# A change to a kernel

A Trainium2 kernel in Tile for eight cores. Each change is traced through the code before it is run; then its result is given, and at the end why.

## The inputs

From the reference program:

~~~python
kernel_name = 'mk_prb_d1_jaxref_r4_488456'
_drawn_inputs = setup_float32
def setup_float32(seed: int=0):
    np.random.seed(seed)
    _w = jnp.asarray
    def _L0_attn_setup():
        import jax, jax.numpy as jnp
        import numpy as np
        B, L, D = (4, 1024, 256)
        LN_EPS = 1e-05
        SCAN_EPS = 1e-08
        key = jax.random.key(0)
        ks = jax.random.split(key, 5)
        s = 1.0 / np.sqrt(D)
        return {'X': jax.random.normal(ks[0], (B, L, D), dtype=jnp.float32), 'Wa': jax.random.normal(ks[1], (D, D), dtype=jnp.float32) * s, 'ba': jnp.zeros((D,), dtype=jnp.float32), 'Wb': jax.random.normal(ks[2], (D, D), dtype=jnp.float32) * s, 'bb': jnp.zeros((D,), dtype=jnp.float32), 'Wc': jax.random.normal(ks[3], (D, D), dtype=jnp.float32) * s, 'bc': jnp.zeros((D,), dtype=jnp.float32), 'gamma': jnp.ones((D,), dtype=jnp.float32), 'beta': jnp.zeros((D,), dtype=jnp.float32), 'h0': jax.random.normal(ks[4], (1, D), dtype=jnp.float32)}
    _L0_attn_in = _L0_attn_setup()
    def _L0_ffn_setup():
        import jax, jax.numpy as jnp
        import numpy as np
        EMB = 256
        FF = 4 * EMB
        def _ternary(w):
            scale = jnp.maximum(jnp.mean(jnp.abs(w)), 1e-08)
            w_t = jnp.clip(jnp.round(w / scale), -1.0, 1.0)
            return w + jax.lax.stop_gradient(w_t - w)
        key = jax.random.key(0)
        kx, k1, k2, kb1, kb2 = jax.random.split(key, 5)
        x = jax.random.normal(kx, (4, 512, EMB), dtype=jnp.float32)
        lim1 = 1.0 / np.sqrt(EMB)
        lim2 = 1.0 / np.sqrt(FF)
        W1 = jax.random.uniform(k1, (FF, EMB), jnp.float32, -lim1, lim1)
        b1 = jax.random.uniform(kb1, (FF,), jnp.float32, -lim1, lim1)
        W2 = jax.random.uniform(k2, (EMB, FF), jnp.float32, -lim2, lim2)
        b2 = jax.random.uniform(kb2, (EMB,), jnp.float32, -lim2, lim2)
        return {'x': x, 'W1': W1, 'b1': b1, 'W2': W2, 'b2': b2}
    _L0_ffn_in = _L0_ffn_setup()
    _d = {'L0_attn_X': _L0_attn_in['X'], 'L0_attn_Wa': _L0_attn_in['Wa'], 'L0_attn_ba': _L0_attn_in['ba'], 'L0_attn_Wb': _L0_attn_in['Wb'], 'L0_attn_bb': _L0_attn_in['bb'], 'L0_attn_Wc': _L0_attn_in['Wc'], 'L0_attn_bc': _L0_attn_in['bc'], 'L0_attn_gamma': _L0_attn_in['gamma'], 'L0_attn_beta': _L0_attn_in['beta'], 'L0_attn_h0': _L0_attn_in['h0'], 'L0_ffn_W1': _L0_ffn_in['W1'], 'L0_ffn_b1': _L0_ffn_in['b1'], 'L0_ffn_W2': _L0_ffn_in['W2'], 'L0_ffn_b2': _L0_ffn_in['b2']}
    _x0 = _d['L0_attn_X']
    _d['L0_attn_X'] = jax.random.normal(jax.random.fold_in(jax.random.key(0), 1), (4, 1024, 256), dtype=_x0.dtype)
    del _x0
    return _d
def setup_float32(seed=0):
    import zlib
    import numpy as np
    out = dict(_drawn_inputs(seed))
    spreads = {'L0_attn_ba': (0.0, 0.8),
     'L0_attn_bb': (0.0, 2.0),
     'L0_attn_bc': (0.0, 2.0),
     'L0_attn_gamma': (1.0, 0.6),
     'L0_attn_beta': (0.0, 0.8)}
    factors = {'L0_attn_Wa': 8.0,
     'L0_attn_Wb': 8.0,
     'L0_attn_Wc': 8.0,
     'L0_attn_h0': 39.373,
     'L0_ffn_b1': 24.272,
     'L0_ffn_b2': 64.0}
    for name, (base, spread) in spreads.items():
        noise = np.random.default_rng([zlib.crc32(name.encode()), seed]).standard_normal(out[name].shape)
        drawn = base * np.exp(spread * noise) if base else spread * noise
        out[name] = jnp.asarray(drawn.astype(out[name].dtype))
    for name, factor in factors.items():
        out[name] = (out[name] * factor).astype(out[name].dtype)
    return out
def setup_inputs():
    return {k: jnp.asarray(v).astype(jnp.bfloat16) for k, v in setup_float32(0).items()}
~~~

## The kernel

This version passes the check below.

~~~python
import math
import concourse.tile as tile
from concourse import masks, mybir
from concourse.replica_groups import get_cc_xor_peer_info
EPS = 1e-5
SCAN_EPS = 1e-8
HALF_NEG_LN_SCAN_EPS = -0.5 * math.log(SCAN_EPS)
ALL = ("core_a", "core_b", "hbm")
def input_shard_spec():
    return {
        "L0_attn_X": (("core_a", "core_b"), "hbm", None),
        "L0_attn_Wb": (ALL, None),
        "L0_attn_Wc": (ALL, None),
        "L0_ffn_W1": (ALL, None),
        "L0_ffn_W2": (None, ALL),
    }
def kernel(tc, ins, outs):
    nc = tc.nc
    dt = mybir.dt
    bf, f32, u16, i16 = dt.bfloat16, dt.float32, dt.uint16, dt.int16
    A = mybir.AluOpType
    AF = mybir.ActivationFunctionType
    AX = mybir.AxisListType
    ET = mybir.EngineType
    x_in = ins["L0_attn_X"]
    out = outs[0]
    with (
        tc.sbuf_pool(name="sb", bufs=1) as sb,
        tc.psum_pool(name="ps", bufs=1) as ps,
    ):
        every = sb.tile([128, 2, 4, 4, 256], bf, name="every")
        parts = sb.tile([128, 8, 4], f32, name="parts")
        wbc = sb.tile([128, 2, 2, 8, 32], bf, name="wbc")
        wall = [sb.tile([128, 8, 256], bf, name=f"wall{i}") for i in range(2)]
        cin = [sb.tile([128, 1], f32, name=f"cin{e}") for e in range(2)]
        hin = [sb.tile([128, 1], f32, name=f"hin{e}") for e in range(2)]
        remote = [t[:] for t in (every, parts, wbc, *wall, *cin, *hin)]
        with (
            tc.manual_schedule(engines={ET.PE, ET.DVE, ET.Activation, ET.Pool, ET.SP}),
            tc.collective(replica_groups=[list(range(8))], shared_outs=remote, sems=23) as cc,
        ):
            s_part, s_bc = cc.sems[0], cc.sems[1]
            s_w, s_c, s_h, s_out = cc.sems[2:4], cc.sems[4:6], cc.sems[6:8], cc.sems[11:23]
            s_sent, s_mine, s_fin = cc.sems[8:11]
            n_sent = nc.gpsimd.remote_dma_broadcast_local_sem_inc
            def to(arm, xor):
                pi = get_cc_xor_peer_info(arm.logical, xor)
                return dict(pid=pi.peer_pid, routing_id=pi.peer_routing_id, dma_engine_mask=pi.peer_dma_mask)
            def engines_to(arm, xor):
                return bin(get_cc_xor_peer_info(arm.logical, xor).peer_dma_mask).count("1")
            def engines_from(arm, xor):
                return bin(get_cc_xor_peer_info(arm.logical ^ xor, xor).peer_dma_mask).count("1")
            x = sb.tile([128, 4, 256], bf, name="x")
            xr = x_in[0].rearrange("(c p j) d -> c p j d", c=2, p=128)
            nc.sync.dma_start(out=x[:, 0:2, :], in_=xr[0])
            nc.scalar.dma_start(out=x[:, 2:4, :], in_=xr[1])
            wraw = sb.tile([128, 512], bf, name="wraw")
            nc.sync.dma_start(out=wraw[:, 0:256], in_=ins["L0_ffn_W1"][:, :])
            nc.scalar.dma_start(out=wraw[:, 256:512].rearrange("p (t f) -> p t f", t=2), in_=ins["L0_ffn_W2"].rearrange("(t p) f -> p t f", p=128))
            wna = sb.tile([128, 2, 256], bf, name="wna")
            nc.sync.dma_start(out=wna[:], in_=ins["L0_attn_Wa"].rearrange("(t p) d -> p t d", p=128))
            bcraw = sb.tile([64, 256], bf, name="bcraw")
            vA = sb.tile([6, 128], bf, name="vA")
            vB = sb.tile([12, 128], bf, name="vB")
            rows = sb.tile([1, 256], bf, name="rows")
            b2 = sb.tile([128, 256], bf, name="b2")
            def vec(eng, dst, name, row, n):
                src = ins[name]
                src = src[0] if len(src.shape) == 2 else src
                eng.dma_start(out=dst[row : row + n, :], in_=src.rearrange("(r c) -> r c", c=128))
            nc.sync.dma_start(out=bcraw[0:32, :], in_=ins["L0_attn_Wb"][:, :])
            nc.sync.dma_start(out=bcraw[32:64, :], in_=ins["L0_attn_Wc"][:, :])
            vec(nc.gpsimd, vA, "L0_attn_ba", 4, 2)
            vec(nc.sync, vA, "L0_attn_gamma", 0, 2)
            vec(nc.sync, vA, "L0_attn_beta", 2, 2)
            onesb = sb.tile([128, 128], bf, name="onesb")
            nc.vector.memset(onesb[:], 1.0)
            ident = sb.tile([128, 128], bf, name="ident")
            masks.make_identity(nc, ident[:])
            half = sb.tile([128, 128], bf, name="half")
            nc.gpsimd.tensor_scalar(out=half[:], in0=ident[:], scalar1=0.5, scalar2=None, op0=A.mult)
            mhalf = sb.tile([128, 1], f32, name="mhalf")
            nc.vector.memset(mhalf[:], -0.5)
            minus1 = sb.tile([128, 1], bf, name="minus1")
            nc.vector.memset(minus1[:], -1.0)
            ones = sb.tile([128, 128], f32, name="ones")
            nc.vector.memset(ones[:], 1.0)
            zeros = sb.tile([128, 512], f32, name="zeros")
            nc.vector.memset(zeros[:], 0.0)
            junk = sb.tile([128, 1], f32, name="junk")
            nc.scalar.activation(junk[:], mhalf[:], AF.Softplus)
            cc.wait_entry_barrier(synchronizes=remote)
            nc.sync.dma_start(out=rows[:], in_=ins["L0_attn_bb"].rearrange("(o d) -> o d", o=1))
            vec(nc.sync, vB, "L0_attn_h0", 0, 2)
            vec(nc.sync, vB, "L0_attn_bc", 2, 2)
            vec(nc.sync, vB, "L0_ffn_b1", 4, 8)
            nc.sync.dma_start(out=b2[:], in_=ins["L0_ffn_b2"].rearrange("(o d) -> o d", o=1).broadcast_to([128, 256]))
            def bank(i, shape, dtype, name):
                return ps.tile(shape, dtype, tag=f"b{i}", bufs=1, name=name)
            warm = bank(5, [128, 512], f32, "warm")
            def keep_warm(n):
                for _ in range(n):
                    nc.tensor.matmul(warm[:], lhsT=onesb[:], rhs=onesb[:, None, :].broadcast_to([128, 4, 128]), start=True, stop=True)
            keep_warm(7)
            st = sb.tile([128, 4, 6], f32, name="st")
            mv = sb.tile([128, 4, 2], f32, name="mv")
            vz = sb.tile([128, 4], f32, name="vz")
            vx = sb.tile([128, 4], f32, name="vx")
            rz = sb.tile([128, 4], f32, name="rz")
            rx = sb.tile([128, 4], f32, name="rx")
            z = [sb.tile([128, 256], bf, name=f"z{j}") for j in range(4)]
            xn = [sb.tile([128, 256], bf, name=f"xn{j}") for j in range(4)]
            r = [sb.tile([128, 2, 256], f32, name=f"r{c}") for c in range(2)]
            xb = [sb.tile([128, 2, 256], f32, name=f"xb{c}") for c in range(2)]
            def add_b2(c):
                for jj in range(2):
                    nc.gpsimd.tensor_tensor(out=xb[c][:, jj, :], in0=x[:, 2 * c + jj, :], in1=b2[:], op=A.add)
            def bn_stats(j):
                nc.vector.bn_stats(out=st[:, j, :], in_=x[:, j, :])
            def bn_aggr(j):
                nc.vector.bn_aggr(out=mv[:, j, :], in_=st[:, j : j + 1, :])
            def rsqrt(dst, v, j, n):
                sl = slice(j, j + n)
                nc.gpsimd.tensor_tensor(out=dst[:, sl], in0=v[:, sl], in1=mhalf[:].broadcast_to([128, n]), op=A.pow)
            def norm(eng, dst, j, rs):
                eng.tensor_scalar(out=dst[:], in0=x[:, j, :], scalar1=mv[:, j, 0:1], scalar2=rs[:, j : j + 1], op0=A.subtract, op1=A.mult)
            part = sb.tile([128, 4], f32, name="part")
            aw = sb.tile([128, 512], bf, name="aw")
            def var_z(j, n):
                sl = slice(j, j + n)
                nc.vector.tensor_scalar(out=vz[:, sl], in0=mv[:, sl, 1], scalar1=1.0 + EPS, scalar2=EPS * EPS, op0=A.mult, op1=A.add)
                rsqrt(rz, vz, j, n)
            bn_stats(0)
            bn_stats(1)
            bn_aggr(0)
            bn_aggr(1)
            bn_stats(2)
            var_z(0, 2)
            bn_stats(3)
            bn_aggr(2)
            bn_aggr(3)
            for i in range(2):
                sl = slice(256 * i, 256 * i + 256)
                nc.scalar.activation(aw[:, sl], wraw[:, sl], AF.Relu, scale=2.0, accum_out=part[:, i : i + 1])
            sums = bank(3, [128, 2], f32, "sums")
            for i in range(2):
                for k in range(2):
                    nc.tensor.matmul(sums[:, i : i + 1], lhsT=wraw[:, (2 * i + k) * 128 : (2 * i + k + 1) * 128], rhs=minus1[:], start=k == 0, stop=k == 1)
            nc.scalar.copy(part[:, 2:4], sums[:])
            cc.remote_dma_broadcast_einops(parts[:], part[:], remote_sem=s_part, repeat="R p f -> S p R f", local_sem=s_sent)
            var_z(2, 2)
            tw = bank(4, [128, 1024], bf, "tw")
            for k in range(4):
                nc.tensor.transpose(tw[:, k * 128 : (k + 1) * 128], wraw[:, k * 128 : (k + 1) * 128], ident[:])
            twa = bank(2, [128, 2, 256], bf, "twa")
            for k in range(2):
                for e in range(2):
                    nc.tensor.transpose(twa[:, k, e * 128 : (e + 1) * 128], wna[:, e, k * 128 : (k + 1) * 128], ident[:])
            waT = sb.tile([128, 2, 256], bf, name="waT")
            nc.scalar.copy(waT[:], twa[:])
            tz = {}
            def turn_z(j):
                c, jj = divmod(j, 2)
                for k in range(2):
                    if jj == 0:
                        tz[c, k] = bank(((6, 7), (3, 5))[c][k], [128, 256], bf, f"tz{c}{k}")
                    nc.tensor.transpose(tz[c, k][:, jj * 128 : (jj + 1) * 128], z[j][:, k * 128 : (k + 1) * 128], ident[:])
            tbc = bank(1, [128, 2, 64], bf, "tbc")
            for k in range(2):
                nc.tensor.transpose(tbc[:, k, :], bcraw[:, k * 128 : (k + 1) * 128], ident[0:64, 0:64])
            mbc = sb.tile([128, 2, 2, 32], bf, name="mbc")
            nc.scalar.copy(mbc[:].rearrange("p k w f -> p k (w f)"), tbc[:])
            norm(nc.vector, z[0], 0, rz)
            norm(nc.vector, z[1], 1, rz)
            nc.vector.tensor_scalar(out=vx[:], in0=mv[:, :, 1], scalar1=EPS, scalar2=None, op0=A.add)
            rsqrt(rx, vx, 0, 4)
            tvA = bank(0, [128, 6], bf, "tvA")
            nc.tensor.transpose(tvA[:], vA[:], ident[0:6, 0:6])
            vAT = sb.tile([128, 6], f32, name="vAT")
            nc.vector.tensor_copy(vAT[:], tvA[:])
            gam, bet, ba = vAT[:, 0:2], vAT[:, 2:4], vAT[:, 4:6]
            turn_z(0)
            turn_z(1)
            cc.wait_inc(s_part, 16, acquire=[parts[:]])
            tot = sb.tile([128, 2], f32, name="tot")
            sc = sb.tile([128, 2], f32, name="sc")
            inv = sb.tile([128, 2], f32, name="inv")
            total = tw[:, 512:576].bitcast(f32)
            nc.tensor.matmul(total, lhsT=ones[:], rhs=parts[:].rearrange("p r w -> p (r w)"), start=True, stop=True)
            onesr = onesb[0:1, None, :].broadcast_to([1, 4, 128])
            pb = [bank(2, [128, 512], f32, "pb0")]
            def add_bb(e):
                nc.tensor.matmul(pb[e][:], lhsT=rows[:, e * 128 : (e + 1) * 128], rhs=onesr, start=True, stop=False)
            add_bb(0)
            norm(nc.vector, z[2], 2, rz)
            norm(nc.vector, z[3], 3, rz)
            turn_z(2)
            turn_z(3)
            cc.remote_dma_broadcast_einops(wbc[:], mbc[:], remote_sem=s_bc, repeat="R p k w f -> S p k w R f", local_sem=s_sent)
            norm(nc.gpsimd, xn[0], 0, rx)
            norm(nc.gpsimd, xn[1], 1, rx)
            zT = [sb.tile([128, 512], bf, name=f"zT{k}") for k in range(2)]
            vBT = sb.tile([128, 12], f32, name="vBT")
            h0, bc, b1 = vBT[:, 0:2], vBT[:, 2:4], vBT[:, 4:12]
            bah = sb.tile([128, 2, 2], f32, name="bah")
            pa = [bank(e, [128, 512], f32, f"pa{e}") for e in range(2)]
            in_order = [t[:].rearrange("d (c j p) -> d c p j", c=2, j=2) for t in zT]
            def affine_z(c):
                sl = slice(256 * c, 256 * c + 256)
                nc.vector.tensor_scalar(out=zT[0][:, sl], in0=tz[c, 0][:], scalar1=gam[:, 0:1], scalar2=bet[:, 0:1], op0=A.mult, op1=A.add)
                nc.scalar.activation(zT[1][:, sl], tz[c, 1][:], AF.Identity, bias=bet[:, 1:2], scale=gam[:, 1:2])
            def project_a(c):
                for e in range(2):
                    for k in range(2):
                        nc.tensor.matmul(pa[e][:, 256 * c : 256 * c + 256], lhsT=waT[:, k, e * 128 : (e + 1) * 128], rhs=in_order[k][:, c], start=k == 0, stop=k == 1)
            nc.vector.tensor_reduce(out=tot[:], in_=total.rearrange("p (r g w) -> p w r g", g=2, w=2), op=A.add, axis=AX.XY)
            affine_z(0)
            nc.vector.tensor_scalar(out=sc[:], in0=tot[:], scalar1=1.0 / 262144.0, scalar2=1e-8, op0=A.mult, op1=A.max)
            nc.vector.tensor_scalar(out=bah[:, 0, :], in0=ba, scalar1=-1.0, scalar2=None, op0=A.mult)
            nc.vector.reciprocal(inv[:], sc[:])
            affine_z(1)
            project_a(0)
            project_a(1)
            pb.append(bank(3, [128, 512], f32, "pb1"))
            add_bb(1)
            tvB = bank(5, [128, 12], bf, "tvB")
            nc.tensor.transpose(tvB[:], vB[:], ident[0:12, 0:12])
            q = [sb.tile([128, 256], i16, name=f"q{i}") for i in range(2)]
            wt = [sb.tile([128, 256], bf, name=f"wt{i}") for i in range(2)]
            def send_w(i):
                cc.remote_dma_broadcast_einops(wall[i][:], wt[i][:], remote_sem=s_w[i], repeat="R p f -> S p R f", local_sem=s_sent)
            def scale_w(i):
                nc.vector.tensor_scalar(out=q[i][:], in0=tw[:, 256 * i : 256 * i + 256], scalar1=inv[:, i : i + 1], scalar2=1.0, op0=A.mult, op1=A.min)
            def clip_w(i):
                nc.vector.tensor_scalar(out=wt[i][:], in0=q[i][:], scalar1=-1.0, scalar2=None, op0=A.max)
            scale_w(0)
            norm(nc.vector, xn[2], 2, rx)
            clip_w(0)
            scale_w(1)
            norm(nc.vector, xn[3], 3, rx)
            clip_w(1)
            send_w(0)
            sp = [sb.tile([128, 512], f32, name=f"sp{e}") for e in range(2)]
            cs = [sb.tile([128, 512], f32, name=f"cs{e}") for e in range(2)]
            spsum = sb.tile([128, 1], f32, name="spsum")
            msg = sb.tile([128, 2], f32, name="msg")
            nc.scalar.activation(sp[0][:], pa[0][:], AF.Softplus, bias=bah[:, 0, 0:1], scale=-1.0)
            nc.scalar.activation(sp[1][:], pa[1][:], AF.Softplus, bias=bah[:, 0, 1:2], scale=-1.0, accum_out=spsum[:])
            nc.vector.tensor_tensor_scan(cs[0][:], sp[0][:], zeros[:], 0.0, A.add, A.add)
            for e, total_sp in ((1, spsum[:]), (0, cs[0][:, 511:512])):
                nc.gpsimd.tensor_scalar(out=msg[:, e : e + 1], in0=total_sp, scalar1=-0.5, scalar2=HALF_NEG_LN_SCAN_EPS, op0=A.mult, op1=A.add)
                for arm in tc.SwitchCoreId([ET.Pool], n=128):
                    if arm.logical % 2 == 0:
                        cc.remote_dma(cin[e][:], msg[:, e : e + 1], remote_sem=s_c[e], local_sem=s_mine, **to(arm, 1))
                        cc.wait_inc(s_mine, engines_to(arm, 1), acquire_for_writing=[msg[:, e : e + 1]])
                        nc.gpsimd.memset(cin[e][:], HALF_NEG_LN_SCAN_EPS)
                    else:
                        cc.wait_inc(s_c[e], engines_from(arm, 1), acquire=[cin[e][:]])
                        cc.wait_inc(s_h[e], engines_from(arm, 1), acquire=[hin[e][:]])
            nc.scalar.activation(junk[:], mhalf[:], AF.Gelu)
            cc.wait_inc(s_bc, 16, acquire=[wbc[:]])
            def project(w, t, e):
                for k in range(2):
                    nc.tensor.matmul(t[:], lhsT=wbc[:, k, w, 4 * e : 4 * e + 4, :].rearrange("p r f -> p (r f)"), rhs=in_order[k], start=k == 0 and w == 1, stop=k == 1)
                return t
            project(0, pb[0], 0)
            project(0, pb[1], 1)
            tx = bank(6, [128, 2, 512], bf, "tx")
            for j in range(4):
                for k in range(2):
                    nc.tensor.transpose(tx[:, k, j * 128 : (j + 1) * 128], xn[j][:, k * 128 : (k + 1) * 128], ident[:])
            pc = [project(1, bank(4, [128, 512], f32, "pc0"), 0)]
            xT = sb.tile([128, 2, 512], bf, name="xT")
            def evacuate_x(c):
                nc.vector.tensor_copy(xT[:, :, 256 * c : 256 * c + 256], tx[:, :, 256 * c : 256 * c + 256])
            nc.vector.tensor_copy(vBT[:], tvB[:])
            nc.vector.tensor_scalar(out=bah[:, 1, :], in0=ba, scalar1=0.5, scalar2=None, op0=A.mult)
            evacuate_x(0)
            nc.vector.tensor_tensor_scan(cs[1][:], sp[1][:], zeros[:], 0.0, A.add, A.add)
            send_w(1)
            for i in range(2):
                cc.wait_inc(s_w[i], 16, acquire=[wall[i][:]])
            hT = [sb.tile([128, 8, 256], bf, name=f"hT{c}") for c in range(2)]
            acc = {}
            ph = {}
            def alloc_ph(p):
                ph[p] = bank((7, 5, 0, 6, 2)[p], [128, 2, 256], f32, f"ph{p}") if p < 5 else ph[p - 5]
            def ffn1(p):
                c, g = divmod(p, 4)
                if p not in ph:
                    alloc_ph(p)
                for i in range(2):
                    for k in range(2):
                        nc.tensor.matmul(ph[p][:, i, :], lhsT=wall[0][:, 2 * g + i, k * 128 : (k + 1) * 128], rhs=xT[:, k, c * 256 : (c + 1) * 256], start=k == 0, stop=k == 1)
            def gelu(p):
                c, g = divmod(p, 4)
                for i in range(2):
                    f = 2 * g + i
                    nc.scalar.activation(hT[c][:, f, :], ph[p][:, i, :], AF.Gelu, bias=b1[:, f : f + 1])
            def alloc_acc():
                acc[0] = bank(3, [128, 2, 256], f32, "acc0")
                for jj in range(2):
                    acc[0, jj] = acc[0][:, jj, :]
                    acc[1, jj] = ph[3 + jj][:, 0, :]
            def ffn2(p, tiles=(0, 1)):
                c, g = divmod(p, 4)
                for i in range(2):
                    for jj in tiles:
                        nc.tensor.matmul(acc[c, jj], lhsT=hT[c][:, 2 * g + i, jj * 128 : (jj + 1) * 128], rhs=wall[1][:, 2 * g + i, :], start=g + i == 0 and (c, jj) != (0, 1), stop=False, skip_group_check=True)
            def add_y(c, tiles=(0, 1)):
                for e in range(2):
                    for jj in tiles:
                        nc.tensor.matmul(acc[c, jj][:, e * 128 : (e + 1) * 128], lhsT=y_sb[e][:, 256 * c : 256 * c + 256].rearrange("d (p j) -> d j p", j=2)[:, jj, :], rhs=half[:], start=False, stop=e == 1, skip_group_check=True)
            a_sb, w_sb, u_sb = {}, {}, {}
            def tanh_a(e):
                t = sb.tile([128, 512], f32, name=f"ta{e}")
                nc.scalar.activation(t[:], pa[e][:], AF.Tanh, bias=bah[:, 1, e : e + 1], scale=0.5)
                a_sb[e] = sb.tile([128, 512], f32, name=f"a{e}")
                nc.gpsimd.tensor_scalar(out=a_sb[e][:], in0=t[:], scalar1=0.5, scalar2=0.5, op0=A.mult, op1=A.add)
            def tanh_w(e):
                w_sb[e] = sb.tile([128, 512], f32, name=f"tw{e}")
                nc.scalar.activation(w_sb[e][:], cs[e][:], AF.Tanh, bias=cin[e][:], scale=-0.5)
            def residual(c):
                for jj in range(2):
                    j = 2 * c + jj
                    nc.gpsimd.tensor_tensor(out=r[c][:, jj, :], in0=xb[c][:, jj, :], in1=xn[j][:], op=A.add)
            def send_h(arm, e):
                cc.remote_dma(hin[e][:], h_sb[e][:, 511:512], remote_sem=s_h[e], local_sem=s_mine, **to(arm, 1))
                cc.wait_inc(s_mine, engines_to(arm, 1), acquire_for_writing=[h_sb[e][:]], block_collective=e == 1)
            def make_u(e):
                u_sb[e] = sb.tile([128, 512], f32, name=f"u{e}")
                nc.vector.scalar_tensor_tensor(out=u_sb[e][:], in0=w_sb[e][:], scalar=1.0, in1=pb[e][:], op0=A.add, op1=A.mult)
            h_sb = [sb.tile([128, 512], f32, name=f"h{e}") for e in range(2)]
            def scan_h(e, first, lo=0, hi=512):
                nc.vector.tensor_tensor_scan(h_sb[e][:, lo:hi], a_sb[e][:, lo:hi], u_sb[e][:, lo:hi], first, A.mult, A.add)
            y_sb = [sb.tile([128, 512], bf, name=f"y{e}") for e in range(2)]
            def make_y(c, e):
                sl = slice(256 * c, 256 * c + 256)
                nc.vector.scalar_tensor_tensor(out=y_sb[e][:, sl], in0=pc[e][:, sl], scalar=bc[:, e : e + 1], in1=h_sb[e][:, sl], op0=A.add, op1=A.mult)
            add_b2(0)
            tanh_a(0)
            tanh_w(0)
            tanh_w(1)
            tanh_a(1)
            for p in range(4):
                ffn1(p)
            evacuate_x(1)
            h2 = sb.tile([128, 2], f32, name="h2")
            nc.vector.tensor_scalar(out=h2[:], in0=h0, scalar1=2.0, scalar2=None, op0=A.mult)
            make_u(0)
            make_u(1)
            ffn1(4)
            pc.append(project(1, bank(1, [128, 512], f32, "pc1"), 1))
            for p in range(5, 8):
                alloc_ph(p)
            alloc_acc()
            fo = sb.tile([128, 4, 256], bf, name="fo")
            ov = out.rearrange("b (h c p j) d -> h c p b j d", h=2, c=2, p=128)
            pieces = ((0, (0, 1)), (1, (0,)), (1, (1,)))
            def finish(arm, i):
                c, tiles = pieces[i]
                rank = arm.logical % 8
                t0, t1 = tiles[0], tiles[-1] + 1
                sl = slice(2 * c + t0, 2 * c + t1)
                dst = fo[:, sl, :] if rank else every[:, 0, 0, sl, :]
                if c:
                    nc.vector.tensor_tensor(out=dst[:, 0, :], in0=acc[1, t0], in1=r[1][:, t0, :], op=A.add)
                else:
                    nc.vector.tensor_tensor(out=dst, in0=acc[0][:], in1=r[0][:], op=A.add)
                if rank:
                    cc.remote_dma(every[:, rank % 2, rank // 2, sl, :], dst, remote_sem=s_out[4 * i + 2 * (rank % 2) + rank // 4], local_sem=s_fin, **to(arm, rank))
                    cc.wait_inc(s_fin, engines_to(arm, rank), acquire_for_writing=[dst], block_collective=i == 2)
            near, far = (0, 1), (2, 3)
            def store(arm, i, h, bs):
                c, tiles = pieces[i]
                t0, t1 = tiles[0], tiles[-1] + 1
                sl = slice(2 * c + t0, 2 * c + t1)
                bsl = slice(bs[0], bs[-1] + 1)
                for group in (near, far):
                    senders = [b for b in bs if b in group and 2 * b + h]
                    if senders:
                        n = sum(engines_from(arm, 2 * b + h) for b in senders)
                        cc.wait_inc(s_out[4 * i + 2 * h + group[0] // 2], n, acquire=[every[:, h, b : b + 1, sl, :] for b in senders])
                src, dst = every[:, h, bsl, sl, :], ov[h, c][:, bsl, t0:t1, :]
                eng = (nc.sync, nc.gpsimd, nc.scalar)[i] if bs == far else nc.sync
                eng.dma_start(out=dst.rearrange("p b j d -> p b (j d)"), in_=src.rearrange("p b j d -> p b (j d)"))
            cc.wait_inc(s_sent, 4 * n_sent, acquire_for_writing=[part[:], mbc[:], wt[0][:], wt[1][:]], block_collective=True)
            for arm in tc.SwitchCoreId([ET.PE, ET.DVE, ET.Activation, ET.Pool, ET.SP], n=128):
                rank = arm.logical % 8
                even = rank % 2 == 0
                gelu(0)
                gelu(1)
                residual(0)
                ffn2(0)
                ffn1(5)
                ffn2(1)
                gelu(2)
                ffn2(2)
                gelu(3)
                gelu(4)
                ffn2(3)
                scan_h(0, h2[:, 0:1] if even else hin[0][:])
                if even:
                    send_h(arm, 0)
                    scan_h(1, h2[:, 1:2])
                    send_h(arm, 1)
                    make_y(0, 0)
                    make_y(0, 1)
                    add_y(0)
                    make_y(1, 0)
                    finish(arm, 0)
                    make_y(1, 1)
                    add_b2(1)
                    residual(1)
                else:
                    add_b2(1)
                    residual(1)
                gelu(5)
                ffn1(6)
                gelu(6)
                ffn1(7)
                gelu(7)
                if even:
                    ffn2(4)
                else:
                    ffn2(4, (0,))
                    scan_h(1, hin[1][:], 0, 256)
                    make_y(0, 0)
                    make_y(0, 1)
                    add_y(0)
                    scan_h(1, h_sb[1][:, 255:256], 256, 512)
                    finish(arm, 0)
                    make_y(1, 0)
                    make_y(1, 1)
                    ffn2(4, (1,))
                ffn2(5)
                ffn2(6)
                ffn2(7, (0,))
                add_y(1, (0,))
                finish(arm, 1)
                ffn2(7, (1,))
                add_y(1, (1,))
                finish(arm, 2)
                if rank == 0:
                    for i, h, bs in (
                        (0, 0, (0,)), (0, 0, (1,)), (0, 0, far), (0, 1, near), (0, 1, far),
                        (1, 0, near + far), (1, 1, near), (2, 0, near), (2, 1, near),
                        (1, 1, far), (2, 0, far), (2, 1, far),
                    ):
                        store(arm, i, h, bs)
~~~

## The check

Each version is built for the chip and then run in the instruction-level simulator with its race detector on. The run must end, and the outputs must be finite and agree with the reference within bounds. A version can fail by a data race, a semaphore race, a deadlock, NaN or inf, wrong values, a read of memory that it has not written, or a refusal by the build. The simulator fills memory that was never written with NaN and refuses most reads of bytes that still belong to an earlier tile. Tile gives a tile its slot at its first write; tiles of one tag take their slots in the order in which the code first writes them, while other ready work may be reordered; a deadlock over slots is found when the kernel is built. The race detector takes semaphore waits and drains, with what follows from them, as order. Queue order serves between TensorE's matmuls and transposes, except in the row-tile case below; on another engine it does not order a compute instruction's write after an earlier compute instruction's read, whatever the distance. It also counts as data races, when nothing orders them, two engines on one PSUM bank and 32-partition quadrant, reads included; two matmuls from different row tiles of one tiling mode into one bank and quadrant; and two Pool instructions in which different Q7 cores both read or both write the same 16 partitions, the cores being counted from each operand's start partition. A wait on an engine's compute instruction covers its earlier compute instructions. Most reads of SBUF or PSUM bytes last written under another tensor's name are refused, padding included.

## Change 1, to the kernel above

~~~diff
--- before.py
+++ after.py
@@ -112,8 +112,8 @@
             xn = [sb.tile([128, 256], bf, name=f"xn{j}") for j in range(4)]
             r = [sb.tile([128, 2, 256], f32, name=f"r{c}") for c in range(2)]
             xb = [sb.tile([128, 2, 256], f32, name=f"xb{c}") for c in range(2)]
-            def add_b2(c):
-                for jj in range(2):
+            def add_b2(c, tiles=(0, 1)):
+                for jj in tiles:
                     nc.gpsimd.tensor_tensor(out=xb[c][:, jj, :], in0=x[:, 2 * c + jj, :], in1=b2[:], op=A.add)
             def bn_stats(j):
                 nc.vector.bn_stats(out=st[:, j, :], in_=x[:, j, :])
@@ -298,7 +298,7 @@
                     f = 2 * g + i
                     nc.scalar.activation(hT[c][:, f, :], ph[p][:, i, :], AF.Gelu, bias=b1[:, f : f + 1])
             def alloc_acc():
-                acc[0] = bank(3, [128, 2, 256], f32, "acc0")
+                acc[0] = bank(1, [128, 2, 256], f32, "acc0")
                 for jj in range(2):
                     acc[0, jj] = acc[0][:, jj, :]
                     acc[1, jj] = ph[3 + jj][:, 0, :]
@@ -311,7 +311,7 @@
                 for e in range(2):
                     for jj in tiles:
                         nc.tensor.matmul(acc[c, jj][:, e * 128 : (e + 1) * 128], lhsT=y_sb[e][:, 256 * c : 256 * c + 256].rearrange("d (p j) -> d j p", j=2)[:, jj, :], rhs=half[:], start=False, stop=e == 1, skip_group_check=True)
-            a_sb, w_sb, u_sb = {}, {}, {}
+            a_sb, w_sb = {}, {}
             def tanh_a(e):
                 t = sb.tile([128, 512], f32, name=f"ta{e}")
                 nc.scalar.activation(t[:], pa[e][:], AF.Tanh, bias=bah[:, 1, e : e + 1], scale=0.5)
@@ -327,8 +327,8 @@
             def send_h(arm, e):
                 cc.remote_dma(hin[e][:], h_sb[e][:, 511:512], remote_sem=s_h[e], local_sem=s_mine, **to(arm, 1))
                 cc.wait_inc(s_mine, engines_to(arm, 1), acquire_for_writing=[h_sb[e][:]], block_collective=e == 1)
+            u_sb = [sb.tile([128, 512], f32, name=f"u{e}") for e in range(2)]
             def make_u(e):
-                u_sb[e] = sb.tile([128, 512], f32, name=f"u{e}")
                 nc.vector.scalar_tensor_tensor(out=u_sb[e][:], in0=w_sb[e][:], scalar=1.0, in1=pb[e][:], op0=A.add, op1=A.mult)
             h_sb = [sb.tile([128, 512], f32, name=f"h{e}") for e in range(2)]
             def scan_h(e, first, lo=0, hi=512):
@@ -337,20 +337,21 @@
             def make_y(c, e):
                 sl = slice(256 * c, 256 * c + 256)
                 nc.vector.scalar_tensor_tensor(out=y_sb[e][:, sl], in0=pc[e][:, sl], scalar=bc[:, e : e + 1], in1=h_sb[e][:, sl], op0=A.add, op1=A.mult)
-            add_b2(0)
+            add_b2(0, (0,))
+            tanh_w(0)
             tanh_a(0)
-            tanh_w(0)
+            add_b2(0, (1,))
             tanh_w(1)
             tanh_a(1)
-            for p in range(4):
+            for p in range(3):
                 ffn1(p)
-            evacuate_x(1)
+            pc.append(pb[1])
             h2 = sb.tile([128, 2], f32, name="h2")
             nc.vector.tensor_scalar(out=h2[:], in0=h0, scalar1=2.0, scalar2=None, op0=A.mult)
             make_u(0)
-            make_u(1)
+            evacuate_x(1)
+            ffn1(3)
             ffn1(4)
-            pc.append(project(1, bank(1, [128, 512], f32, "pc1"), 1))
             for p in range(5, 8):
                 alloc_ph(p)
             alloc_acc()
@@ -391,17 +392,20 @@
                 gelu(0)
                 gelu(1)
                 residual(0)
+                if even:
+                    scan_h(0, h2[:, 0:1])
+                    send_h(arm, 0)
+                make_u(1)
                 ffn2(0)
                 ffn1(5)
+                project(1, pb[1], 1)
                 ffn2(1)
                 gelu(2)
                 ffn2(2)
                 gelu(3)
                 gelu(4)
                 ffn2(3)
-                scan_h(0, h2[:, 0:1] if even else hin[0][:])
                 if even:
-                    send_h(arm, 0)
                     scan_h(1, h2[:, 1:2])
                     send_h(arm, 1)
                     make_y(0, 0)
@@ -413,6 +417,8 @@
                     add_b2(1)
                     residual(1)
                 else:
+                    scan_h(0, hin[0][:])
+                    make_y(0, 0)
                     add_b2(1)
                     residual(1)
                 gelu(5)
@@ -425,7 +431,6 @@
                 else:
                     ffn2(4, (0,))
                     scan_h(1, hin[1][:], 0, 256)
-                    make_y(0, 0)
                     make_y(0, 1)
                     add_y(0)
                     scan_h(1, h_sb[1][:, 255:256], 256, 512)
~~~

### Trace

1. Hunks, in order.
 - `add_b2(c, tiles=(0, 1))`: Pool writes to `xb[c][:, jj, :]` can be split by tile.
 - `acc[0] = bank(1, ...)`: tag b3 becomes b1; shape is still [128, 2, 256] f32, 2 KiB per partition, one bank.
 - `u_sb` becomes a list of two tiles named ahead of `make_u`; the dict goes.
 - Before the switch: `add_b2(0)` is split in two, `tanh_w(0)` precedes `tanh_a(0)`, and `ffn1` runs for p = 0, 1, 2 and then 3 and 4 after `evacuate_x(1)`. `pc.append(pb[1])` replaces a new tile pc1 in bank 1, and `make_u(1)` and the w=1, e=1 projection leave.
 - In the arms: on even cores `scan_h(0)` and `send_h(arm, 0)` come first. On all cores `make_u(1)` follows, and `project(1, pb[1], 1)` sits after `ffn1(5)`.
 - Odd cores run `scan_h(0, hin[0][:])` and `make_y(0, 0)` before `add_b2(1)`, and the later `make_y(0, 0)` is removed.

2. `add_b2`. The calls are (0, (0,)), (0, (1,)) and, in the arms, `add_b2(1)` with both tiles. `xb[0][:, 0, :]` and `xb[0][:, 1, :]` are both written before `residual(0)` reads them. Operands are bf16 and f32 SBUF at partition 0, so each Q7 core works on its own 16 partitions. Between the two calls Pool runs only `a_sb[0]` of `tanh_a(0)`, on other bytes. All four slices keep a writer.

3. Tag b1. First writes in order were tbc, pa1, pc1; they are now tbc, pa1, acc0. Could acc0 land on pa1 while pa1 is still read? pa1's readers are the `sp[1]` softplus and `tanh_a(1)`, both ScalarE and both before the switch. The first write of acc0 is `ffn2(0)` in an arm, so its slot depends on accessors that all lie ahead. Neither reader needs anything from `ffn2(0)`, so the slot wait has no cycle.

4. Accumulation bits in bank 1. `ffn2(0)` with i=0 issues jj=0 with start true, then jj=1 with start false. The Trainium skill's PSUM page says the first flag clears bits over the whole 2 KiB bank in the written quadrants, after which an unflagged matmul overwrites. Output M is 128, so all four quadrants are cleared. jj=1 therefore overwrites pa1's leftovers, and i=1, g=1..3 and `add_y(0)` accumulate. No other start goes to bank 1 in between: `ffn1(5)` writes bank 7, and the new projection writes bank 3.

5. Tag b3. The sequence is sums, tz10, pb1, and nothing follows. pb1 therefore stays live through the arms, and pc[1] is pb1 under its own name; no tile takes its bytes before `make_y` reads them.

6. Contents of pb1. `add_bb(1)` starts the group and `project(0, pb[1], 1)` stops it at k=1. Does the w=1 projection add onto the old sum? `start=k == 0 and w == 1` is true at k=0, so it overwrites all 512 columns, and k=1 adds. The value equals the former pc1: same `wbc[:, k, 1, 4:8, :]` and same `in_order[k]`, both still unmodified.

7. Is the old pb1 needed after that overwrite? Its only reader is `u_sb[1] = (w_sb[1] + 1) * pb[1]`. In code order `make_u(1)` precedes `project(1, pb[1], 1)` in both kinds of arm, so the tracked write-after-read makes TensorE wait for VectorE. Then `make_y(0, 1)` and `make_y(1, 1)`, later in code, read pc[1] after the matmuls. Each of these access pairs on bank 3 is between two engines on one tile, so it is ordered. On odd cores `make_y(0, 0)` reads pc0 in bank 4, which was projected long before.

8. Tag order for `ph`. The banks are 7, 5, 0, 6, 2. ph2 (bank 0) follows pa0, last read by `tanh_a(0)`. ph3 (bank 6) follows tx, whose last read, `evacuate_x(1)`, now comes ahead of `ffn1(3)`. ph4 (bank 2) follows pb0, read by `make_u(0)`. `ffn1(4)` reads `xT[:, k, 256:512]`, written by `evacuate_x(1)`. `ffn1(0..3)` needs only columns 0..255, from `evacuate_x(0)`.

9. A cycle before the switch? ScalarE order is tanh_w(0), tanh_a(0), tanh_w(1), tanh_a(1). tanh_w(0) needs `cs[0]` and `cin[0]`; the even core's message comes from its own softplus and scan, not from the odd core's later work. VectorE's `make_u(0)` waits for tanh_w(0), then `evacuate_x(1)` runs, then TensorE's `ffn1(3)`. TensorE at `ffn1(2)` waits for tanh_a(0) only. All edges run forward.

10. Cycle in the arms, even core. VectorE: scan_h(0), make_u(1), scan_h(1), make_y. TensorE: ffn2(0), ffn1(5), project, ffn2(1..3). The projection waits for make_u(1), which needs w_sb[1] and pb1 only. `scan_h(0)` needs a_sb[0], u_sb[0] and h2, all before the switch. `u_sb[1]` is written by `make_u(1)` before `scan_h(1)` reads it.

11. Odd core. VectorE: make_u(1), scan_h(0, hin[0]), make_y(0, 0), then later scan_h(1, hin[1]). hin[0] depends on the even core's scan_h(0), which is now earlier and needs nothing that odd produces after its own scan. make_u(1) lies ahead of the hin wait, so the projection is not held by the peer. The removed `make_y(0, 0)` has its replacement before `add_y(0)`, so y_sb[0] columns 0..255 are written once and in time.

12. Semaphores. `send_h(arm, 0)` still pairs one remote DMA with one `wait_inc(s_mine, engines_to(arm, 1))`, and `send_h(arm, 1)` still follows it with its `block_collective`. On Pool the order remains residual(0), send 0, send 1, add_b2(1), residual(1); no Pool instruction moved across a send. s_h[0] and s_h[1] are distinct and their counts are unchanged. How `wait_inc` is lowered is not printed, but nothing here changes its order relative to another s_mine user.

13. Operand legality. `make_u(1)` and `make_y` each have one PSUM tensor input. Every VectorE operand starts at partition 0, so no quadrant mismatch arises. SBUF: `u0` and `u1` have the same names and size as before, so there is no growth. PSUM loses one tile.

14. Weighing. No fault was found. The riskiest access is `project(1, pb[1], 1)` overwriting a bank VectorE reads; it is closed by `make_u(1)` standing earlier in both arms and by `start=k == 0 and w == 1`. The acc0 move is closed by pa1's readers all lying before the switch. The forecast is a pass.

Verdict before the run: it passes the check (chance of passing: 88 in 100).

### Result

The version passed the check.

## Why change 1 passed

A near version deadlocked:

~~~text
concourse.bass_interp.DeadlockException: Deadlock detected!
Tile acc0_1025 (needed by I-1035, InstMatmult from kernel.py::309) is waiting for a slot of tag 'b3' of pool 'ps' (bufs=1); all of that tag's slots are held by pb1_277.
If the tiles on a line above must be live at the same time, raise bufs= for their tag or give some of them another tag.
Core 0, ins I-1036, InstMatmult from kernel.py::309 deadlocked waiting for instruction I-1035, InstMatmult from kernel.py::309 to start in instruction I-1036
Core 0, ins I-1037, InstMatmult from kernel.py::309 deadlocked waiting for instruction I-1036, InstMatmult from kernel.py::309 to start in instruction I-1037
[cut]
~~~

From that version to this one:

~~~diff
--- before.py
+++ after.py
@@ -299,5 +299,5 @@
                     nc.scalar.activation(hT[c][:, f, :], ph[p][:, i, :], AF.Gelu, bias=b1[:, f : f + 1])
             def alloc_acc():
-                acc[0] = bank(3, [128, 2, 256], f32, "acc0")
+                acc[0] = bank(1, [128, 2, 256], f32, "acc0")
                 for jj in range(2):
                     acc[0, jj] = acc[0][:, jj, :]
@@ -346,5 +346,5 @@
             for p in range(3):
                 ffn1(p)
-            pc.append(project(1, bank(1, [128, 512], f32, "pc1"), 1))
+            pc.append(pb[1])
             h2 = sb.tile([128, 2], f32, name="h2")
             nc.vector.tensor_scalar(out=h2[:], in0=h0, scalar1=2.0, scalar2=None, op0=A.mult)
@@ -393,6 +393,11 @@
                 gelu(1)
                 residual(0)
+                if even:
+                    scan_h(0, h2[:, 0:1])
+                    send_h(arm, 0)
+                make_u(1)
                 ffn2(0)
                 ffn1(5)
+                project(1, pb[1], 1)
                 ffn2(1)
                 gelu(2)
@@ -402,7 +407,4 @@
                 ffn2(3)
                 if even:
-                    scan_h(0, h2[:, 0:1])
-                    send_h(arm, 0)
-                    make_u(1)
                     scan_h(1, h2[:, 1:2])
                     send_h(arm, 1)
@@ -416,5 +418,4 @@
                     residual(1)
                 else:
-                    make_u(1)
                     scan_h(0, hin[0][:])
                     make_y(0, 0)
~~~

The easiest break was the slot under `acc0`. Its first write is `ffn2(0)` inside an arm, and with `bufs=1` it must wait until every reader of the tag's earlier tile is done. Here `acc[0] = bank(1, ...)` follows pa1, whose last readers are the softplus into `sp[1]` and `tanh_a(1)`, both before the switch, so that slot is free.

The near version kept `acc[0] = bank(3, ...)`, which follows pb1, while `make_u(1)`, pb1's last reader, stood in the arms after `ffn2(3)` in code order. The message names exactly this: `acc0_1025` waits for tag 'b3', held by `pb1_277`. Why a VectorE read needing only pre-switch data could not run first is not named; likely the release of a tile read in the arms comes only after accesses that follow the waiting matmul, in that arm or in later ones.

The original kernel also had acc0 on bank 3; there `make_u(1)` stood before the switch.

Giving b1 to acc0 displaces pc1, so the w=1 projection reuses pb1. That is sound because `make_u(1)` precedes `project(1, pb[1], 1)` in every arm, and `start=k == 0 and w == 1` overwrites the old sum. The rule deciding the case, one slot per tag held until all accessors finish, comes from the message and Tile's release rule.

On a chip. No chip run of this version is shown, and a pass in the simulator leaves that open.

The trace in hindsight. Step 3 decided it: acc0 follows pa1, and both pa1 readers lie ahead of the switch. Steps 5 to 7 close the other half, the reuse of pb1 as pc[1]. 

Step 12 left the lowering of `wait_inc` open. By default it executes nothing; the even arm's `block_collective=e == 1` makes the second a Pool wait. The order there is unchanged. The pass settles, for the build and simulator, that the moved `make_u(1)`, the earlier `scan_h(0)` and the slot chain of bank 1 make no cycle.

To carry over. When a PSUM tile's last read moves into switch arms, check which tile takes that tag next and whether its first write stands in the arms too; with `bufs=1`, choose a tag whose readers all end before the switch.
